# Denominator sums of the last batches redistributed over GpSimd, VectorE and TensorE in the decoder-layer kernel

A Trainium2 kernel in raw Bass, reviewed for correctness before it was run.

## The reference

~~~python
import numpy as np
import jax
import jax.numpy as jnp
def _softmax(x, axis=-1):
    return jax.nn.softmax(x, axis=axis)
def _gelu(x):
    return jax.nn.gelu(x, approximate=True)
def _silu(x):
    return jax.nn.silu(x)
def _sigmoid(x):
    return jax.nn.sigmoid(x)
def _layernorm(x, axis=-1, eps=1e-05):
    m = jnp.mean(x, axis=axis, keepdims=True)
    v = jnp.var(x, axis=axis, keepdims=True)
    return (x - m) / jnp.sqrt(v + eps)
def _scatter_add(tgt, idx, src, axis=0):
    return tgt.at[idx].add(src)
def _segment_sum(src, seg, n):
    return jax.ops.segment_sum(src, seg, n)
kernel_name = 'mk_decoder_preln_d1_seqx_r8_e9bd60'
def setup_inputs(seed: int=0):
    np.random.seed(seed)
    _w = jnp.asarray
    def _rec_inputs():
        import jax
        import jax.numpy as jnp
        _rk = jax.random.key(seed)
        x = -0.0003929 + 0.9999 * jax.random.normal(jax.random.fold_in(_rk, 1), (16, 56, 512), jnp.float32)
        _lenS = 56 - jax.random.randint(jax.random.fold_in(_rk, 7), (16,), 0, max(1, 56 // 4) + 1, jnp.int32)
        _lenS2 = 1500 - jax.random.randint(jax.random.fold_in(_rk, 8), (16,), 0, max(1, 1500 // 4) + 1, jnp.int32)
        _ctx_4096P = jax.random.normal(jax.random.fold_in(_rk, 11), (16, 16, 512), jnp.float32)
        _ctx_4096c = jax.random.dirichlet(jax.random.fold_in(_rk, 511), 0.3 * jnp.ones((16,), jnp.float32), (16, 1500))
        _ctx_4096t = jnp.einsum('bsk,bkd->bsd', _ctx_4096c, _ctx_4096P)
        _ctx_4096t = _ctx_4096t * jax.lax.rsqrt(jnp.mean(jnp.square(_ctx_4096t)) + 1e-12) * 0.953939
        ctx_4096 = 2.81802e-05 + 1.00001 * (_ctx_4096t + 0.3 * jax.random.normal(jax.random.fold_in(_rk, 611), (16, 1500, 512), jnp.float32))
        return (x, ctx_4096)
    x, ctx_4096 = _rec_inputs()
    def _L0_attn_setup():
        import jax, jax.numpy as jnp
        import numpy as np
        B, S, D = (2, 256, 512)
        NH, NKV = (32, 8)
        HD = D // NH
        NREP = NH // NKV
        SCALE = HD ** (-0.5)
        key = jax.random.key(seed)
        kx, kq, kk, kv, ko = jax.random.split(key, 5)
        s = 0.02
        return {'x': jax.random.normal(kx, (B, S, D), dtype=jnp.float32), 'wq': jax.random.normal(kq, (D, NH * HD), dtype=jnp.float32) * s, 'wk': jax.random.normal(kk, (D, NKV * HD), dtype=jnp.float32) * s, 'wv': jax.random.normal(kv, (D, NKV * HD), dtype=jnp.float32) * s, 'wo': jax.random.normal(ko, (NH * HD, D), dtype=jnp.float32) * s}
    _L0_attn_all = _L0_attn_setup()
    _L0_attn_in = {k: v for k, v in _L0_attn_all.items() if k in ('wq', 'wk', 'wv', 'wo')}
    del _L0_attn_all
    def _L0_xattn_setup():
        import jax, jax.numpy as jnp
        import numpy as np
        B, N, NKV = (2, 256, 256)
        E = 512
        H = 16
        HD = E // H
        LQ = E // 8
        LKV = E // 16
        key = jax.random.key(seed)
        ks = jax.random.split(key, 6)
        Q = jax.random.normal(ks[0], (B, N, E), dtype=jnp.float32)
        K = jax.random.normal(ks[1], (B, NKV, E), dtype=jnp.float32)
        Wq_d = jax.random.normal(ks[2], (E, LQ), dtype=jnp.float32) / np.sqrt(E)
        W_qk = jax.random.normal(ks[3], (LQ, H * LKV), dtype=jnp.float32) / np.sqrt(LQ)
        Wkv_d = jax.random.normal(ks[4], (E, LKV), dtype=jnp.float32) / np.sqrt(E)
        Wv_u = jax.random.normal(ks[5], (LKV, H * HD), dtype=jnp.float32) / np.sqrt(LKV)
        return {'Q': Q, 'K': K, 'Wq_d': Wq_d, 'W_qk': W_qk, 'Wkv_d': Wkv_d, 'Wv_u': Wv_u}
    _L0_xattn_all = _L0_xattn_setup()
    _L0_xattn_in = {k: v for k, v in _L0_xattn_all.items() if k in ('Wq_d', 'W_qk', 'Wkv_d', 'Wv_u')}
    del _L0_xattn_all
    def _L0_ffn_setup():
        import jax, jax.numpy as jnp
        import numpy as np
        B, T, D_IN, D_OUT = (8, 256, 512, 512)
        N_LORAS, RANK = (16, 32)
        SCALING = 1.0
        key = jax.random.key(seed)
        ks = jax.random.split(key, 8)
        std = 1.0 / D_IN ** 0.5
        x = jax.random.normal(ks[0], (B, T, D_IN), dtype=jnp.float32)
        idx = jax.random.randint(ks[1], (B,), 0, N_LORAS)
        gate = jax.nn.one_hot(idx, N_LORAS, dtype=jnp.float32)
        kernel = jax.random.normal(ks[2], (D_IN, D_OUT), dtype=jnp.float32) * std
        bias = jnp.zeros((D_OUT,), dtype=jnp.float32)
        lora_A = jax.random.normal(ks[3], (N_LORAS, RANK, D_IN), dtype=jnp.float32) * std
        lora_B = jax.random.normal(ks[4], (N_LORAS, D_OUT, RANK), dtype=jnp.float32) * 0.01
        lora_A_shared = jax.random.normal(ks[5], (RANK, D_IN), dtype=jnp.float32) * std
        lora_B_shared = jax.random.normal(ks[6], (D_OUT, RANK), dtype=jnp.float32) * 0.01
        return {'x': x, 'gate': gate, 'kernel': kernel, 'bias': bias, 'lora_A': lora_A, 'lora_B': lora_B, 'lora_A_shared': lora_A_shared, 'lora_B_shared': lora_B_shared}
    _L0_ffn_all = _L0_ffn_setup()
    _L0_ffn_in = {k: v for k, v in _L0_ffn_all.items() if k in ('gate', 'kernel', 'bias', 'lora_A', 'lora_B', 'lora_A_shared', 'lora_B_shared')}
    del _L0_ffn_all
    return {'x': x, 'ctx_4096': ctx_4096, 'L0_attn_wq': _L0_attn_in['wq'], 'L0_attn_wk': _L0_attn_in['wk'], 'L0_attn_wv': _L0_attn_in['wv'], 'L0_attn_wo': _L0_attn_in['wo'], 'L0_xattn_Wq_d': _L0_xattn_in['Wq_d'], 'L0_xattn_W_qk': _L0_xattn_in['W_qk'], 'L0_xattn_Wkv_d': _L0_xattn_in['Wkv_d'], 'L0_xattn_Wv_u': _L0_xattn_in['Wv_u'], 'L0_ffn_gate': _L0_ffn_in['gate'], 'L0_ffn_kernel': _L0_ffn_in['kernel'], 'L0_ffn_bias': _L0_ffn_in['bias'], 'L0_ffn_lora_A': _L0_ffn_in['lora_A'], 'L0_ffn_lora_B': _L0_ffn_in['lora_B'], 'L0_ffn_lora_A_shared': _L0_ffn_in['lora_A_shared'], 'L0_ffn_lora_B_shared': _L0_ffn_in['lora_B_shared']}
def reference(x, ctx_4096, L0_attn_wq, L0_attn_wk, L0_attn_wv, L0_attn_wo, L0_xattn_Wq_d, L0_xattn_W_qk, L0_xattn_Wkv_d, L0_xattn_Wv_u, L0_ffn_gate, L0_ffn_kernel, L0_ffn_bias, L0_ffn_lora_A, L0_ffn_lora_B, L0_ffn_lora_A_shared, L0_ffn_lora_B_shared):
    import jax
    import jax.numpy as jnp
    def _L0_attn_ref(x, wq, wk, wv, wo):
        import jax, jax.numpy as jnp
        import numpy as np
        B, S, D = (2, 256, 512)
        NH, NKV = (32, 8)
        HD = D // NH
        NREP = NH // NKV
        SCALE = HD ** (-0.5)
        b, s, _ = x.shape
        q = (x @ wq).reshape(b, s, NH, HD)
        k = (x @ wk).reshape(b, s, NKV, HD)
        v = (x @ wv).reshape(b, s, NKV, HD)
        k = jnp.repeat(k, NREP, axis=2)
        v = jnp.repeat(v, NREP, axis=2)
        scores = jnp.einsum('bihd,bjhd->bhij', q, k) * SCALE
        causal = jnp.tril(jnp.ones((s, s), dtype=bool))
        scores = jnp.where(causal, scores, jnp.finfo(scores.dtype).min)
        attn = jax.nn.softmax(scores, axis=-1)
        out = jnp.einsum('bhij,bjhd->bihd', attn, v)
        out = out.reshape(b, s, NH * HD)
        return out @ wo
    def _L0_xattn_ref(Q, K, Wq_d, W_qk, Wkv_d, Wv_u):
        import jax, jax.numpy as jnp
        import numpy as np
        B, N, NKV = (2, 256, 256)
        E = 512
        H = 16
        HD = E // H
        LQ = E // 8
        LKV = E // 16
        b, n, _ = Q.shape
        nkv = K.shape[1]
        C_q = Q @ Wq_d
        C_kv = K @ Wkv_d
        CqWqk = (C_q @ W_qk).reshape(b, n, H, LKV)
        scores = jnp.einsum('bnhl,bkl->bhnk', CqWqk, C_kv) / jnp.sqrt(jnp.asarray(LKV, dtype=Q.dtype))
        attn = jax.nn.softmax(scores, axis=-1)
        V_up = (C_kv @ Wv_u).reshape(b, nkv, H, HD)
        out = jnp.einsum('bhnk,bkhd->bnhd', attn, V_up)
        return out.reshape(b, n, H * HD)
    def _L0_ffn_ref(x, gate, kernel, bias, lora_A, lora_B, lora_A_shared, lora_B_shared):
        import jax, jax.numpy as jnp
        import numpy as np
        B, T, D_IN, D_OUT = (8, 256, 512, 512)
        N_LORAS, RANK = (16, 32)
        SCALING = 1.0
        base_out = jnp.matmul(x, kernel) + bias
        b = gate.shape[0]
        x_flat = x.reshape(b, -1, x.shape[-1])
        A_eff = jnp.einsum('bn,nri->bri', gate, lora_A)
        B_eff = jnp.einsum('bn,nor->bor', gate, lora_B)
        Ax = jnp.einsum('bri,bti->btr', A_eff, x_flat)
        delta_flat = jnp.einsum('bor,btr->bto', B_eff, Ax)
        Ax_s = jnp.einsum('ri,bti->btr', lora_A_shared, x_flat)
        delta_flat = delta_flat + jnp.einsum('or,btr->bto', lora_B_shared, Ax_s)
        delta = delta_flat.reshape(x.shape[:-1] + (kernel.shape[-1],))
        return base_out + (SCALING * delta).astype(base_out.dtype)
    x = x + _L0_attn_ref(_layernorm(x, axis=-1), L0_attn_wq, L0_attn_wk, L0_attn_wv, L0_attn_wo)
    x = x + _L0_xattn_ref(_layernorm(x, axis=-1), ctx_4096, L0_xattn_Wq_d, L0_xattn_W_qk, L0_xattn_Wkv_d, L0_xattn_Wv_u)
    x = x + _L0_ffn_ref(_layernorm(x, axis=-1), L0_ffn_gate, L0_ffn_kernel, L0_ffn_bias, L0_ffn_lora_A, L0_ffn_lora_B, L0_ffn_lora_A_shared, L0_ffn_lora_B_shared)
    return x
_drawn_inputs = setup_inputs
def setup_inputs(seed=0):
    import zlib
    import numpy as np
    out = dict(_drawn_inputs(seed))
    spreads = {'L0_ffn_bias': (0.0, 0.1)}
    factors = {'L0_attn_wq': 6.385, 'L0_attn_wk': 6.392}
    for name, (base, spread) in spreads.items():
        noise = np.random.default_rng([zlib.crc32(name.encode()), seed]).standard_normal(out[name].shape)
        drawn = base * np.exp(spread * noise) if base else spread * noise
        out[name] = jnp.asarray(drawn.astype(out[name].dtype))
    for name, factor in factors.items():
        out[name] = (out[name] * factor).astype(out[name].dtype)
    return out
~~~

## The kernel before

This version passed the check below.

Parts that the change does not touch are left out, as marked.

~~~python
from contextlib import ExitStack
import concourse.bass as bass
from concourse import mybir
F32 = mybir.dt.float32
F32R = mybir.dt.float32r
ALU = mybir.AluOpType
ACT = mybir.ActivationFunctionType
AX = mybir.AxisListType
B, S, D = 16, 56, 512
PAIRS = B // 2
SLOT = 64
CH = D // 128
G, R, HD = 8, 4, 16
H, L = 16, 32
LQ = D // 8
NK = 1500
KT = NK // 4
KC = 125
KG = KT // KC
HN = H * S
HALF = HN // 2
ROWT = HN // 128
KP = NK // 3
PIECES = ROWT * 3
RANK, NL = 32, 16
EPS = 1e-5
NEG = -1e30
PR = 8
STB = 2
MXB = 3
GROUPS = 2 * KG
ADDS = 4 * KG - 1
LOOP_BODIES = 2
FIRST_LOOPED, LAST_LOOPED = 1, 6
IDENT_MADE, MASKS_MADE, PADS_MADE, ALL_MADE = 2, 6, 11, 13
PIECES_IN = [3, 2, 4, 3, 0, 0, 0, 3, 4, 1, 3, 0]
STEPS = [
# ... lines 38 to 50 left out
BANK = {"Ah": (1, 0), "A": (1, 0), "CT": (1, 0), "MT": (0, 1), "T1": 1, "K": 1, "Qh": 0, "Q1": 0,
        "S0": 1, "S1": 0, "S2": 1, "S3": 0, "V": 0, "P0": 1, "P1": 0, "P2": 1, "P3": 0, "O1": 0, "Y": 1,
        "DN": 1, "Wh": 0, "W1": 0, "DT": 1, "YT": 1, "T2": 0, "CQ": 0, "H": 1, "T3": 0,
        "F1": 0, "Fh": 1, "F2": 1}
def steps_of(i, g):
    if i == PAIRS:
        for name in LAST_STEPS.get(g, []):
            yield name, PAIRS - 1
        return
    done = sum(PIECES_IN[g // GROUPS * GROUPS:g + 1])
    done += sum(w for h in range(g // GROUPS * GROUPS, g) for name, w in STEPS[h] if name == "M")
    for name, w in STEPS[g]:
        if name == "M":
            if 2 * i + g // GROUPS < B:
                yield name, range(done, done + w)
            done += w
            continue
        n = {"n": i + 1, "f": i - 1, "a": 2 * i + 1, "b": 2 * i + 2, "m": 2 * i, "o": 2 * i + 1}[w]
        if 0 <= n < (PAIRS if w in "nf" else B):
            yield name, n
LAST_STEPS = {6: ["XC"], 7: ["DN", "Y"], 8: ["DT"], 9: ["YT", "N2"], 10: ["T3"], 11: ["F1", "Fh", "F2"]}
def pieces_within(g):
    done = sum(PIECES_IN[g // GROUPS * GROUPS:g])
    done += sum(w for h in range(g // GROUPS * GROUPS, g) for name, w in STEPS[h] if name == "M")
    return range(done, done + PIECES_IN[g])
def decoder_layer(nc, x, ctx_t, wq, wk, wv, wo, wq_d, w_qk, wkv_d, wv_u, gate_t, kern, bias,
                  lora_a, lora_b, lora_as, lora_bs, out):
    with ExitStack() as stack:
        rates = {}
        def sb(name, shape, dt=F32):
            return stack.enter_context(nc.sbuf_tensor(name, shape, dt))
        def bank(name):
            return stack.enter_context(nc.psum_tensor(name, [128, 512], F32))
        def sem(name, per_pair):
            s = stack.enter_context(nc.semaphore(name))
            rates[s.name] = per_pair * LOOP_BODIES
            return s
        ctx_sb = sb("ctx_sb", [128, 2, CH, NK])
        wq_sb = sb("wq_sb", [128, CH, D])
        wk_sb = sb("wk_sb", [128, CH, 128])
# ... lines 91 to 99 left out
        c_st = sb("c_st", [98, 4, NK], F32R)
        c_nat = sb("c_nat", [KC, 4, KG, 128])
        q_st = sb("q_st", [98, 2, 2, HN], F32R)
        q_hl = sb("q_hl", [128, 2, 2, HN // 4], F32R)
        p_ring = sb("p_ring", [KC, PR, HALF])
        acc = sb("acc", [KC, 2, H, 128])
        ox = sb("ox", [128, H, 2, S])
        p1 = sb("p1", [128, R * G, SLOT])
        p1t = sb("p1t", [128, G // 2, R, 128])
        x_sb = sb("x_sb", [128, 2, D])
# ... lines 110 to 142 left out
        lora_raw = [spare[:, 0:2048], spare[:, 2048:4096]]
        lora_eff = [p_ring[0:64, :, :].rearrange("p a b -> p (a b)"),
                    acc[0:64, :, :, :].rearrange("p a h s -> p (a h s)")]
        st_ps = [bank(f"st_ps{n}") for n in range(STB)]
        mx_ps = [bank(f"mx_ps{n}") for n in range(MXB)]
        pv_ps = bank("pv_ps")
        mi_ps = [bank(f"mi_ps{n}") for n in range(2)]
        a_eff = nc.dram_tensor("a_eff", [PAIRS, D, RANK], F32).ap()
        b_eff = nc.dram_tensor("b_eff", [PAIRS, RANK, D], F32).ap()
# ... lines 152 to 166 left out
        m_in = [sem(f"m_in{n}", 32) for n in range(2)]
        q_in = [sem(f"q_in{n}", 0) for n in range(2)]
        for s in q_in:
            rates[s.name] = 16 * 12
        y_out = sem("y_out", 32)
        pool_c = sem("pool_c", 0)
        dve_c = sem("dve_c", 0)
        lora_ps = sem("lora_ps", 0)
        lora_sb = sem("lora_sb", 0)
        ln = [sem("ln0", 3), sem("ln1", 4), sem("ln2", 5)]
        ln_eps = [sem(f"ln_eps{n}", 1) for n in range(3)]
        x3_base = sem("x3_base", 1)
        ln_pow = [sem(f"ln_pow{n}", 1) for n in range(3)]
        st_done = sem("st_done", 48)
        exp_done = sem("exp_done", 48)
        pv_done = sem("pv_done", 12)
        ox_sb = sem("ox_sb", 4)
        acc_done = sem("acc_done", 4 * ADDS)
        mx_done = sem("mx_done", 2 * PIECES)
        red_done = sem("red_done", 2 * PIECES)
        nm_step = sem("nm_step", 2 * 3)
        ps = {}
        for name in BANK:
            if name[-1] == "h":
                continue
            ps[name] = sem("ps_" + name, 2 if name in ("A", "CT", "MT") else 1)
        t1_sb = sem("t1_sb", 1)
        k_sb = sem("k_sb", 2)
        v_sb = sem("v_sb", 4)
        q1_sb = sem("q1_sb", 1)
        s1_sb = sem("s1_sb", 4)
        soft = sem("soft", 4)
        soft_e = sem("soft_e", 2)
        soft_n = sem("soft_n", 6)
        pt_sb = sem("pt_sb", 4)
        o1_sb = sem("o1_sb", 1)
        t2_sb = sem("t2_sb", 1)
# ... lines 204 to 217 left out
        def step_bank(name, n):
            if n == PAIRS - 1 and name in ("DN", "DT"):
                return mx_ps[int(name == "DT")]
            b = BANK[name]
            return mi_ps[b[n % 2] if isinstance(b, tuple) else b]
        def lora_bank(q):
            return [*st_ps, *mx_ps, pv_ps][q % 6]
        block = stack.enter_context(nc.Block())
        def counter(at):
# ... lines 227 to 240 left out
        def _(sp):
# ... lines 242 to 248 left out
            def load_x(n):
                if n >= 2:
                    sp.wait_ge(ln[1], due(ln[1], 4 * (n - 2) + 1))
                for h in range(2):
                    dma(x_sb[h * SLOT:h * SLOT + S, n % 2, :], x[pair_index(n), h]).then_inc(x_in[n % 2], 16)
            def load_ctx(b):
                if b >= 2:
# ... lines 256 to 286 left out
            def store_y(n):
                sp.wait_ge(f2_sb, due(f2_sb, n + 1))
                for h in range(2):
                    dma(out[pair_index(n), h], x3n[h * SLOT:h * SLOT + S, :]).then_inc(y_out, 16)
            sp.wait_ge(dve_c, due(dve_c, 1))
            load_x(0)
# ... lines 293 to 304 left out
            for half in range(2):
                dma(wqk_sb[half * LQ:(half + 1) * LQ, :], w_qk).then_inc(w_cross, 16)
            for t in range(4):
                dma(wvu_sb[t * L:(t + 1) * L, :], wv_u).then_inc(w_cross, 16)
# ... lines 309 to 336 left out
            run_bodies(sp, at, body)
            sp.wait_ge(y_out, due(y_out, 32 * PAIRS + 16))
        @block.tensor
        def _(pe):
# ... lines 341 to 343 left out
            def four_transposes(bank_, src):
                for c in range(4):
                    last = pe.transpose(bank_[:, c * 128:(c + 1) * 128], src[:, c * 128:(c + 1) * 128], ident[:, :])
                return last
            def queries(o, heads):
                for r in heads:
                    for c in range(CH):
                        last = mm(o[:, r * 128:(r + 1) * 128], wq_sb[:, c, r * 128:(r + 1) * 128],
                                  xnt[:, c, :], start=(c == 0), stop=(c == CH - 1))
                return last
            def latents(o, slot, chunks):
                for c in chunks:
                    for t in range(4):
# ... lines 357 to 359 left out
            def step(name, n, i=0, g=0):
# ... lines 361 to 424 left out
                elif name == "CQ":
                    pe.wait_ge(t2_sb, due(t2_sb, n + 1))
                    for c in range(CH // 2):
                        for half in range(2):
                            k = half * (CH // 2) + c
                            last = mm(o[half * LQ:(half + 1) * LQ, 0:128], wqd_sb[:, k, :], xnt[:, k, :],
                                      start=(c == 0), stop=(c == CH // 2 - 1))
                elif name == "H":
# ... lines 433 to 435 left out
                    for j in range(4):
                        for t in range(4):
                            head = 4 * t + j
                            last = mm(o[t * L:(t + 1) * L, j * 2 * S:(j + 1) * 2 * S],
                                      wqk_sb[:, head * L:(head + 1) * L],
                                      cqt[:, :].rearrange("p (b s) -> p b s", b=2)[:, :, 0:S], start=True, stop=True)
                elif name == "Ah":
                    if n % 2 == 0 and n:
                        pe.wait_ge(s1_sb, due(s1_sb, 2 * n + 3))
                    pe.wait_ge(ctx_in[slot], due(ctx_in[slot], 16 * (n // 2 + 1)))
                    latents(o, slot, (0, 1))
                    return
                elif name == "A":
                    last = latents(o, slot, (2, 3))
                elif name == "CT":
                    pe.wait_ge(a_f, due(a_f, n + 1))
                    for k in range(KG):
                        last = pe.transpose(o[0:KC, k * 128:(k + 1) * 128], ct_f[:, k * KC:(k + 1) * KC], ident[:, :])
                elif name == "MT":
                    if n % 2 == 0 and n + 2 < B:
                        pe.wait_ge(s1_sb, due(s1_sb, 2 * n + 8))
                    if n == B - 2:
                        pe.wait_ge(ct_sb, due(ct_sb, B))
                    if n % 2 and n + 1 < B:
                        pe.wait_ge(qh_lo, due(qh_lo, n // 2 + 2))
                    pe.wait_ge(nm_step, due(nm_step, 3 * n + 3))
                    last = pe.transpose(o[0:2 * ROWT, 0:128],
                                        nm_hl[:, :, :].rearrange("p a j -> p (a j)").bitcast(F32), ident[:, :])
                elif name == "Y":
                    if n + 2 >= PAIRS:
                        pe.wait_ge(f2_sb, due(f2_sb, n))
                    pe.wait_ge(ox_sb, due(ox_sb, 4 * n + 4))
                    for h in range(H):
                        t, q = h % 4, h // 4
                        last = mm(o[t * 32:(t + 1) * 32, q * 2 * S:(q + 1) * 2 * S], wvu_sb[:, h * L:(h + 1) * L],
                                  ox[:, h, :, :].rearrange("p b s -> p (b s)"), start=True, stop=True)
                elif name == "DN" and n == PAIRS - 1:
                    pe.wait_ge(acc_done, due(acc_done, 2 * ADDS * (B - 1)))
                    for t in range(4):
                        last = mm(o[t * L:(t + 1) * L, :].rearrange("p (q b s) -> p q b s", q=4, b=2)[:, :, 0, 0:S],
                                  ones[0:KC, :], acc[:, slot, t:H:4, 0:S], start=True, stop=True)
                elif name == "DN":
                    pe.wait_ge(yu_sb, due(yu_sb, n + 1))
                    pe.wait_ge(acc_done, due(acc_done, 4 * ADDS * (n + 1)))
                    for t in range(4):
                        last = mm(o[t * L:(t + 1) * L, :], ones[0:KC, :], acc[:, slot, t:H:4, :], start=True, stop=True)
                elif name == "DT":
                    pe.wait_ge(dn_sb, due(dn_sb, n + 1))
                    last = four_transposes(o, den)
                elif name == "YT":
                    pe.wait_ge(r_sb, due(r_sb, n + 1))
                    pe.wait_ge(yu_sb, due(yu_sb, n + 1))
                    last = four_transposes(o, y_t[:, :, :].rearrange("p q s -> p (q s)"))
                elif name == "T3":
                    if n + 2 == PAIRS:
                        pe.wait_ge(mt_sb, due(mt_sb, B - 1))
                    pe.wait_ge(ln[2], due(ln[2], 5 * n + 5))
                    last = four_transposes(o, x3n)
                elif name == "F1":
                    pe.wait_ge(t3_sb, due(t3_sb, n + 1))
                    pe.wait_ge(ab_in, due(ab_in, 32 * (n + 1)))
                    for c in range(CH):
                        last = mm(o[0:2 * RANK, 0:128], a_sb[:, c, :], xnt[:, c, :],
                                  start=(c == 0), stop=(c == CH - 1))
                elif name == "Fh":
                    if 2 * n + 3 < B:
                        pe.wait_ge(mt_sb, due(mt_sb, 2 * n + 4))
                    for c in range(CH // 2):
                        mm(o[:, :], xnt[:, c, :], kern_sb[:, c, :], start=(c == 0), stop=False)
                    return
                elif name == "F2":
                    for c in range(CH // 2, CH):
                        mm(o[:, :], xnt[:, c, :], kern_sb[:, c, :], start=False, stop=False)
                    pe.wait_ge(f1_sb, due(f1_sb, n + 1))
                    last = mm(o[:, :], ax_t[:, :], b_sb[:, :], start=False, stop=True)
                last.then_inc(ps[name], 1)
            def scores(b, g, t):
                unit = b * 24 + g * 4 + t
                half, k = g // KG, g % KG
                if g == 0 and t == 0:
                    pe.wait_ge(m_in[b % 2], due(m_in[b % 2], 32 * (b // 2 + 1)))
                if unit >= STB:
                    pe.wait_ge(exp_done, due(exp_done, unit - STB + 1))
                mm(st_ps[unit % STB][0:KC, 0:HALF], c_st[:, b % 4, t * KT + k * KC:t * KT + (k + 1) * KC],
                   q_st[:, b // 2 % 2, b % 2, half * HALF:(half + 1) * HALF],
                   start=True, stop=True).then_inc(st_done, 1)
            def sums(b, g):
                half, k = g // KG, g % KG
                pe.wait_ge(exp_done, due(exp_done, b * 24 + g * 4 + 4))
                if g == 0:
                    pe.wait_ge(ct_sb, due(ct_sb, b + 1))
                if k == 0 and b * 2 + half:
                    pe.wait_ge(ox_sb, due(ox_sb, b * 2 + half))
                for t in range(4):
                    unit = b * 24 + g * 4 + t
                    last = mm(pv_ps[t * L:(t + 1) * L, 0:HALF], c_nat[:, b % 4, k, t * L:(t + 1) * L],
                              p_ring[:, unit % PR, :], start=(k == 0), stop=(k == KG - 1))
                last.then_inc(pv_done, 1)
            def last_counts(g):
                b, half, k = B - 1, g // KG, g % KG
                pe.wait_ge(exp_done, due(exp_done, b * 24 + g * 4 + 4))
                if g == 0:
                    pe.wait_ge(red_done, due(red_done, B * PIECES))
                for u in range(4):
                    ring = p_ring[:, (b * 24 + g * 4 + u) % PR, :].rearrange("p (q t s) -> p t q s", q=2, t=4)
                    for t in range(4):
                        cells = mx_ps[0][t * L:(t + 1) * L, :].rearrange("p (q b s) -> p q b s", q=4, b=2)
                        mm(cells[:, half * 2:half * 2 + 2, 1, 0:S], ones[0:KC, :], ring[:, t, :, :],
                           start=(k == 0 and u == 0), stop=(k == KG - 1 and u == 3))
            def maxima(b, p):
                j, k = p // 3, p % 3
                if p == 0:
                    pe.wait_ge(cst_in[b % 4], due(cst_in[b % 4], 16 * 12 * (b // 4 + 1)))
                    pe.wait_ge(q_in[b // 2 % 2], due(q_in[b // 2 % 2], 16 * 12 * (b // 4 + 1)))
                if b * PIECES + p >= MXB:
                    pe.wait_ge(red_done, due(red_done, b * PIECES + p - MXB + 1))
                mm(mx_ps[(b * PIECES + p) % MXB][:, 0:KP], q_st[0:96, b // 2 % 2, b % 2, j * 128:(j + 1) * 128],
                   c_st[0:96, b % 4, k * KP:(k + 1) * KP], start=True, stop=True).then_inc(mx_done, 1)
            def lora_factors(since, until):
                pe.wait_ge(raw_in, due(raw_in, 16 * 3))
                pe.wait_ge(dve_c, due(dve_c, 4))
                for q in range(since, until):
                    if q >= 6:
                        pe.wait_ge(lora_sb, due(lora_sb, q - 5))
                    mm(lora_bank(q)[0:64, :], gkron[:, :, :].rearrange("p i e -> p (i e)"),
                       lora_raw[q // 4][:, q % 4 * 512:(q % 4 + 1) * 512], start=True, stop=True)\
                        .then_inc(lora_ps, 1)
            pe.wait_ge(pool_c, due(pool_c, IDENT_MADE))
# ... lines 564 to 580 left out
            pe.wait_ge(pool_c, due(pool_c, PADS_MADE))
            for name in ("CQ", "H"):
                step(name, 0)
            pe.wait_ge(w_ffn, due(w_ffn, 16 * 3))
            pe.wait_ge(y_out, due(y_out, 16))
            pe.wait_ge(lora_sb, due(lora_sb, 8))
            pe.wait_ge(pool_c, due(pool_c, ALL_MADE))
            def body(i):
                for g in range(2 * GROUPS):
                    part, gg = g // GROUPS, g % GROUPS
                    bs, bm = 2 * i - 1 + part, 2 * i + part
                    todo = pieces_within(g) if bm < B else []
                    bl, gl = (bs, gg - 1) if gg else (bs - 1, GROUPS - 1)
                    for t in range(4):
                        if 0 <= bs < B:
                            scores(bs, gg, t)
                        for p in todo[t:t + 1]:
                            maxima(bm, p)
                        if t == 1 and bl == B - 1:
                            last_counts(gl)
                        if t == 1 and 0 <= bl < B:
                            sums(bl, gl)
                    for name, n in steps_of(i, g):
                        step(name, n, i, g)
            run_bodies(pe, at, body)
        @block.scalar
        def _(act):
            at = [None]
            due = counter(at)
            def copy(dst, src, scale=1.0):
                return act.activation(dst, src, ACT.Copy, scale=scale)
            def step(name, n, i=0, g=0):
                if name == "XC":
                    act.wait_ge(ln[1], due(ln[1], 4 * n + 4))
                    if n + 2 >= PAIRS:
                        act.wait_ge(f2_sb, due(f2_sb, n))
                    copy(x3[:, :], x2_sb[:, n % 2, :]).then_inc(x3_base, 1)
                    return
                if name not in ("T1", "V", "Q1", "P0", "P1", "P2", "P3", "SE0", "SE1", "O1", "T2", "CQ", "H", "A",
                                "CT", "MT", "Y", "DN", "T3", "F1"):
                    return
                if name in ("SE0", "SE1"):
                    k = int(name[2])
                    rows = p1[:, k * 2 * G:(k + 1) * 2 * G, 0:S]
                    act.wait_ge(soft, due(soft, 4 * n + 2 * k + 2))
                    act.activation(rows, rows, ACT.Exp).then_inc(soft_e, 1)
                    return
                o = step_bank(name, n)
                act.wait_ge(ps[name], due(ps[name], n + 1))
                if name == "T1":
                    copy(xnt[:, :, :].rearrange("p c s -> p (c s)"), o[:, :]).then_inc(t1_sb, 1)
                elif name == "V":
                    for b in range(2):
                        for h in range(2):
                            src = o[b * SLOT:(b + 1) * SLOT, 0:128].rearrange("p (g e d) -> p g e d", g=4, e=2)
                            copy(vhat[h * 64:(h + 1) * 64, b, :, h * HD:(h + 1) * HD], src[:, :, h, :])\
                                .then_inc(v_sb, 1)
# ... lines 638 to 649 left out
                elif name == "H":
                    if n >= 2:
                        act.wait_ge(st_done, due(st_done, 24 * (2 * n - 2)))
                    if n:
                        act.wait_ge(q_in[(n - 1) % 2], due(q_in[(n - 1) % 2], 16 * 12 * ((n - 1) // 2 + 1)))
                    copy(q_hl[:, 0, :, :].rearrange("p b (j s) -> p b j s", s=S),
                         o[:, 0:448].rearrange("p (j b s) -> p b j s", j=4, b=2)).then_inc(qh_hi, 1)
                elif name == "A":
                    if n:
                        act.wait_ge(a_lo, due(a_lo, n))
                    copy(ct_f[:, :], o[:, 0:KT]).then_inc(a_f, 1)
                elif name == "CT":
                    copy(c_nat[:, n % 4, :, :].rearrange("p k l -> p (k l)"), o[0:KC, 0:KG * 128])\
                        .then_inc(ct_sb, 1)
                elif name == "MT":
                    if n:
                        act.wait_ge(m_in[(n - 1) % 2], due(m_in[(n - 1) % 2], 32 * ((n - 1) // 2 + 1)))
                    copy(m_t[:, :], o[0:2 * ROWT, 0:128]).then_inc(mt_sb, 1)
                elif name == "Y":
                    copy(y_t[:, :, :].rearrange("p q (b s) -> p q b s", b=2)[:, :, :, 0:S],
                         o[:, 0:448].rearrange("p (q b s) -> p q b s", q=4, b=2)).then_inc(yu_sb, 1)
                elif name == "DN":
                    copy(den[:, :].rearrange("p (q b s) -> p q b s", q=4, b=2)[:, :, :, 0:S],
                         o[:, :].rearrange("p (q b s) -> p q b s", q=4, b=2)[:, :, :, 0:S]).then_inc(dn_sb, 1)
                elif name == "T3":
                    copy(xnt[:, :, :].rearrange("p c s -> p (c s)"), o[:, :]).then_inc(t3_sb, 1)
                elif name == "F1":
                    copy(ax_t[0:2 * RANK, :], o[0:2 * RANK, 0:128]).then_inc(f1_sb, 1)
            def exponentials(b, g):
                half = g // KG
                for t in range(4):
                    unit = b * 24 + g * 4 + t
                    act.wait_ge(st_done, due(st_done, unit + 1))
                    old = unit - PR
                    if old >= 0:
                        act.wait_ge(pv_done, due(pv_done, old // 4 + 1))
                        if old < (B - 1) * 24:
                            act.wait_ge(acc_done, due(acc_done, old // 12 * ADDS + max(old % 12, 1)))
                    act.activation(p_ring[:, unit % PR, :], st_ps[unit % STB][0:KC, 0:HALF], ACT.Exp,
                                   scale=float(L) ** -0.5).then_inc(exp_done, 1)
            def out_of_sums(b, half):
                act.wait_ge(pv_done, due(pv_done, b * 6 + half * KG + KG))
                if b % 2 == 0 and half == 0 and b:
                    act.wait_ge(ps["Y"], due(ps["Y"], b // 2))
                copy(ox[:, half * 8:half * 8 + 8, b % 2, :],
                     pv_ps[:, 0:HALF].rearrange("p (h s) -> p h s", h=8)).then_inc(ox_sb, 1)
            act.wait_ge(dve_c, due(dve_c, 2))
            def lora_out(since, until):
                for q in range(since, until):
                    act.wait_ge(lora_ps, due(lora_ps, q + 1))
                    copy(lora_eff[q // 4][:, q % 4 * 512:(q % 4 + 1) * 512], lora_bank(q)[0:64, :])\
                        .then_inc(lora_sb, 1)
            for name in ("T1", "Q1", "SE0", "SE1", "A", "V", "CT"):
                step(name, 0)
            lora_out(0, 6)
            for name in ("P0", "P1", "P2", "P3", "O1"):
                step(name, 0)
            lora_out(6, 8)
            act.wait_ge(lora_sb, due(lora_sb, 8))
            for k, dst in enumerate((a_eff, b_eff)):
                act.dma_start(dst.rearrange("i (e f) r -> (i e) (f r)", e=8), lora_eff[k][:, 0:2048])\
                    .then_inc(eff_out, 16)
            for name in ("T2", "CQ", "H"):
                step(name, 0)
            act.wait_ge(eff_out, due(eff_out, 32))
            def body(i):
                for g in range(2 * GROUPS):
                    part, gg = g // GROUPS, g % GROUPS
                    bs = 2 * i - 1 + part
                    if 0 <= bs < B:
                        exponentials(bs, gg)
                    bl, gl = (bs, gg - 1) if gg else (bs - 1, GROUPS - 1)
                    if 0 <= bl < B and gl % KG == KG - 1:
                        out_of_sums(bl, gl // KG)
                    for name, n in steps_of(i, g):
                        step(name, n, i, g)
            run_bodies(act, at, body)
        @block.vector
        def _(ve):
            at = [None]
            due = counter(at)
            def statistics(which, n, src):
# ... lines 732 to 736 left out
                ve.bn_aggr(mv[:, which, :], stats[:, which, 0:6]).then_inc(s, 1)
            def normalise(which, n, src, dst):
                ve.wait_ge(ln_pow[which], due(ln_pow[which], n + 1))
                ve.tensor_scalar(dst, src, mv[:, which, 0:1], rstd[:, which, 1:2], ALU.subtract, ALU.mult)\
                    .then_inc(ln[which], 1)
            def step(name, n, i=0, g=0):
# ... lines 743 to 747 left out
                if name == "L0":
                    ve.wait_ge(x_in[slot], due(x_in[slot], 32 * (n // 2 + 1)))
                    statistics(0, n, x_sb[:, slot, :])
                elif name == "N0":
# ... lines 752 to 785 left out
                elif name == "W1":
                    if n >= 2:
                        ve.wait_ge(x3_base, due(x3_base, n - 1))
                    ve.tensor_tensor(x2_sb[:, slot, :], o[:, :], x_sb[:, slot, :], ALU.add).then_inc(ln[1], 1)
                    ve.wait_ge(ln[1], due(ln[1], 4 * n + 1))
                    statistics(1, n, x2_sb[:, slot, :])
                elif name == "H":
                    ve.wait_ge(qh_hi, due(qh_hi, n + 1))
# ... lines 794 to 799 left out
                elif name == "YT":
# ... lines 801 to 806 left out
                    ve.wait_ge(x3_base, due(x3_base, n + 1))
                    ve.tensor_tensor(x3[:, :], x3n[:, :], x3[:, :], ALU.add).then_inc(ln[2], 1)
                    ve.wait_ge(ln[2], due(ln[2], 5 * n + 2))
                    statistics(2, n, x3[:, :])
                elif name == "F2":
                    ve.tensor_tensor(x3n[:, :], o[:, :], x3[:, :], ALU.add).then_inc(f2_sb, 1)
            def softmax(n, k):
                rows = p1[:, k * 2 * G:(k + 1) * 2 * G, 0:S]
                most = sm[:, 0, k * 2 * G:(k + 1) * 2 * G]
                ve.wait_ge(s1_sb, due(s1_sb, 4 * n + 2 * k + 2))
                ve.tensor_reduce(most, rows, AX.X, ALU.max).then_inc(soft, 1)
                ve.wait_ge(soft, due(soft, 4 * n + 2 * k + 1))
                ve.tensor_tensor(rows, rows, most.unsqueeze(2).to_broadcast([128, 2 * G, S]), ALU.subtract)\
                    .then_inc(soft, 1)
            def softmax_end(n, k):
                rows = p1[:, k * 2 * G:(k + 1) * 2 * G, 0:S]
                total, inverse = (sm[:, j, k * 2 * G:(k + 1) * 2 * G] for j in (1, 2))
                ve.wait_ge(soft_e, due(soft_e, 2 * n + k + 1))
                ve.tensor_reduce(total, rows, AX.X, ALU.add).then_inc(soft_n, 1)
                ve.wait_ge(soft_n, due(soft_n, 6 * n + 3 * k + 1))
                ve.reciprocal(inverse, total).then_inc(soft_n, 1)
                ve.wait_ge(soft_n, due(soft_n, 6 * n + 3 * k + 2))
                ve.tensor_tensor(rows, rows, inverse.unsqueeze(2).to_broadcast([128, 2 * G, S]), ALU.mult)\
                    .then_inc(soft_n, 1)
            def reduce_piece(b, p):
                unit = b * PIECES + p
                ve.wait_ge(mx_done, due(mx_done, unit + 1))
                ve.tensor_reduce(mx_p[:, p:p + 1], mx_ps[unit % MXB][:, 0:KP], AX.X, ALU.max).then_inc(red_done, 1)
            def negated_maxima(b):
                ve.wait_ge(red_done, due(red_done, (b + 1) * PIECES))
                ve.tensor_reduce(nm[:, :], mx_p[:, :].rearrange("p (j k) -> p j k", k=3), AX.X, ALU.max, negate=True)\
                    .then_inc(nm_step, 1)
                ve.wait_ge(nm_step, due(nm_step, 3 * b + 1))
                if b:
                    ve.wait_ge(ps["MT"], due(ps["MT"], b))
                ve.tensor_copy(nm_hl[:, 0, :], nm[:, :]).then_inc(nm_step, 1)
                ve.wait_ge(nm_step, due(nm_step, 3 * b + 2))
                ve.tensor_tensor(nm_hl[:, 1, :], nm[:, :], nm_hl[:, 0, :].bitcast(F32), ALU.subtract)\
                    .then_inc(nm_step, 1)
            ve.memset(x_sb[:, :, :], 0.0).then_inc(dve_c, 1)
            ve.memset(vhat[:, :, :, :], 0.0)
            ve.memset(eps_col[:, :], EPS)
            ve.memset(minus_half[:, :], -0.5).then_inc(dve_c, 1)
            step("L0", 0)
            step("N0", 0)
            ve.wait_ge(pool_c, due(pool_c, IDENT_MADE))
            ve.tensor_reduce(gmask[:, :], ident[:, :].rearrange("p (g d) -> p g d", d=HD), AX.X, ALU.add)
            ve.tensor_reduce(e8[:, :], ident[:, :].rearrange("p (a e) -> p e a", e=8), AX.X, ALU.add)\
                .then_inc(dve_c, 1)
            ve.wait_ge(dve_c, due(dve_c, 3))
            step("K", 0)
            ve.wait_ge(pool_c, due(pool_c, MASKS_MADE))
            for name in ("S0", "S1", "S2", "S3"):
                step(name, 0)
            ve.wait_ge(raw_in, due(raw_in, 16 * 3))
            ve.tensor_tensor(gkron[:, :, :], g8[:, :].unsqueeze(2).to_broadcast([128, PAIRS, 8]),
                             e8[:, :].unsqueeze(1).to_broadcast([128, PAIRS, 8]), ALU.mult).then_inc(dve_c, 1)
            for name in ("SM0", "SM1", "SN0", "SN1", "AS"):
                step(name, 0)
            for name in ("W1", "N1", "H"):
                step(name, 0)
            def body(i):
                for g in range(2 * GROUPS):
                    part, gg = g // GROUPS, g % GROUPS
                    bm = 2 * i + part
                    if bm < B:
                        for p in pieces_within(g):
                            reduce_piece(bm, p)
                    for name, n in steps_of(i, g):
                        step(name, n, i, g)
            run_bodies(ve, at, body)
        @block.gpsimd
        def _(po):
            at = [None]
            due = counter(at)
            def add_up(b, half, since=1, until=ADDS):
                if 0 <= b < B:
                    base = (b * 2 + half) * ADDS
                    dst = acc[:, b // 2 % 2, half * 8:(half + 1) * 8, b % 2 * SLOT:b % 2 * SLOT + S]
                for k in range(since, until + 1):
                    if 0 <= b < B:
                        unit = (b * 2 + half) * 12 + k
                        po.wait_ge(exp_done, due(exp_done, unit + 1))
                        if k == 1:
                            first = p_ring[:, (unit - 1) % PR, :].rearrange("p (h s) -> p h s", s=S)
                        else:
                            po.wait_ge(acc_done, due(acc_done, base + k - 1))
                            first = dst
                        po.tensor_tensor(dst, first, p_ring[:, unit % PR, :].rearrange("p (h s) -> p h s", s=S),
                                         ALU.add).then_inc(acc_done, 1)
            def power(which, n):
                if not 0 <= n < PAIRS:
                    return
                po.wait_ge(ln[which], due(ln[which], (3 * n + 2, 4 * n + 3, 5 * n + 4)[which]))
                po.tensor_tensor(rstd[:, which, 0:1], mv[:, which, 1:2], eps_col[:, :], ALU.add)\
                    .then_inc(ln_eps[which], 1)
                po.wait_ge(ln_eps[which], due(ln_eps[which], n + 1))
# ... lines 904 to 911 left out
            make(po.affine_select(out=ident[:, :], in_=ident[:, :], compare_op=ALU.not_equal, fill=1.0,
                                  base=0, pattern=[[-1, 128]], channel_multiplier=1))
            assert made[0] == IDENT_MADE
            po.wait_ge(dve_c, due(dve_c, 2))
            power(0, 0)
            make(po.memset(cmask[:, :], 0.0))
            for h in range(2):
                half_mask = cmask[h * SLOT:(h + 1) * SLOT, :]
                make(po.affine_select(out=half_mask, in_=half_mask, compare_op=ALU.is_ge, fill=NEG, base=0,
                                      pattern=[[-1, S]], channel_multiplier=1))
            make(po.memset(p1[:, :, S:SLOT], 0.0))
            assert made[0] == MASKS_MADE
            make(po.memset(ones[:, :], 1.0))
            make(po.memset(y_t[:, :, :], 0.0))
            make(po.memset(ax_t[64:96, :], 1.0))
# ... lines 927 to 945 left out
def kernel(**inputs):
# ... lines 947 to 971 left out
    for name, value in arrays.items():
        value = np.ascontiguousarray(value)
        feed[f"in_{name}"] = value
        ins[name] = nc.dram_tensor(f"in_{name}", value.shape, mybir.dt.from_np(value.dtype), kind="ExternalInput").ap()
    out = nc.dram_tensor("out_y", (PAIRS, 2, S, D), F32, kind="ExternalOutput").ap()
# ... lines 977 to 980 left out
~~~

## The change

The cross-attention softmax denominators are running sums of the exponentials in `p_ring`, which GpSimd adds into `acc`. To shorten the tail, three late half-batches, `DVE_HALVES`, move to VectorE with a semaphore of their own, `acc_dve`. The final half-batch, `PE_HALF`, stays with TensorE as ones-matmuls straight into PSUM. The helpers `pool_adds` and `dve_adds` restate the waits in ScalarE, TensorE and GpSimd, and the last `DN` step now also reduces the first half of batch 15 from `acc`.

~~~diff
--- before.py
+++ after.py
@@ -68,8 +68,14 @@
         n = {"n": i + 1, "f": i - 1, "a": 2 * i + 1, "b": 2 * i + 2, "m": 2 * i, "o": 2 * i + 1}[w]
         if 0 <= n < (PAIRS if w in "nf" else B):
             yield name, n
 LAST_STEPS = {6: ["XC"], 7: ["DN", "Y"], 8: ["DT"], 9: ["YT", "N2"], 10: ["T3"], 11: ["F1", "Fh", "F2"]}
+DVE_HALVES = [(B - 3, 1), (B - 2, 1), (B - 1, 0)]
+PE_HALF = (B - 1, 1)
+def pool_adds(b, half):
+    return ADDS * (b * 2 + half - sum(h < (b, half) for h in DVE_HALVES))
+def dve_adds(b, half):
+    return ADDS * sum(h < (b, half) for h in DVE_HALVES)
 def pieces_within(g):
     done = sum(PIECES_IN[g // GROUPS * GROUPS:g])
     done += sum(w for h in range(g // GROUPS * GROUPS, g) for name, w in STEPS[h] if name == "M")
     return range(done, done + PIECES_IN[g])
@@ -181,8 +187,9 @@
         exp_done = sem("exp_done", 48)
         pv_done = sem("pv_done", 12)
         ox_sb = sem("ox_sb", 4)
         acc_done = sem("acc_done", 4 * ADDS)
+        acc_dve = sem("acc_dve", 0)
         mx_done = sem("mx_done", 2 * PIECES)
         red_done = sem("red_done", 2 * PIECES)
         nm_step = sem("nm_step", 2 * 3)
         ps = {}
@@ -469,15 +476,20 @@
                         t, q = h % 4, h // 4
                         last = mm(o[t * 32:(t + 1) * 32, q * 2 * S:(q + 1) * 2 * S], wvu_sb[:, h * L:(h + 1) * L],
                                   ox[:, h, :, :].rearrange("p b s -> p (b s)"), start=True, stop=True)
                 elif name == "DN" and n == PAIRS - 1:
-                    pe.wait_ge(acc_done, due(acc_done, 2 * ADDS * (B - 1)))
-                    for t in range(4):
-                        last = mm(o[t * L:(t + 1) * L, :].rearrange("p (q b s) -> p q b s", q=4, b=2)[:, :, 0, 0:S],
-                                  ones[0:KC, :], acc[:, slot, t:H:4, 0:S], start=True, stop=True)
+                    pe.wait_ge(acc_done, due(acc_done, pool_adds(B, 0)))
+                    pe.wait_ge(acc_dve, due(acc_dve, dve_adds(B, 0)))
+                    for b, heads in ((0, H), (1, H // 2)):
+                        for t in range(4):
+                            cells = o[t * L:(t + 1) * L, :].rearrange("p (q b s) -> p q b s", q=4, b=2)
+                            last = mm(cells[:, 0:heads // 4, b, 0:S], ones[0:KC, :],
+                                      acc[:, slot, t:heads:4, b * SLOT:b * SLOT + S], start=True, stop=True)
                 elif name == "DN":
                     pe.wait_ge(yu_sb, due(yu_sb, n + 1))
-                    pe.wait_ge(acc_done, due(acc_done, 4 * ADDS * (n + 1)))
+                    pe.wait_ge(acc_done, due(acc_done, pool_adds(2 * n + 2, 0)))
+                    if n == PAIRS - 2:
+                        pe.wait_ge(acc_dve, due(acc_dve, dve_adds(2 * n + 2, 0)))
                     for t in range(4):
                         last = mm(o[t * L:(t + 1) * L, :], ones[0:KC, :], acc[:, slot, t:H:4, :], start=True, stop=True)
                 elif name == "DT":
                     pe.wait_ge(dn_sb, due(dn_sb, n + 1))
@@ -530,12 +542,12 @@
                     unit = b * 24 + g * 4 + t
                     last = mm(pv_ps[t * L:(t + 1) * L, 0:HALF], c_nat[:, b % 4, k, t * L:(t + 1) * L],
                               p_ring[:, unit % PR, :], start=(k == 0), stop=(k == KG - 1))
                 last.then_inc(pv_done, 1)
-            def last_counts(g):
-                b, half, k = B - 1, g // KG, g % KG
+            def last_counts(b, g):
+                half, k = g // KG, g % KG
                 pe.wait_ge(exp_done, due(exp_done, b * 24 + g * 4 + 4))
-                if g == 0:
+                if k == 0:
                     pe.wait_ge(red_done, due(red_done, B * PIECES))
                 for u in range(4):
                     ring = p_ring[:, (b * 24 + g * 4 + u) % PR, :].rearrange("p (q t s) -> p t q s", q=2, t=4)
                     for t in range(4):
@@ -595,10 +607,10 @@
                         if 0 <= bs < B:
                             scores(bs, gg, t)
                         for p in todo[t:t + 1]:
                             maxima(bm, p)
-                        if t == 1 and bl == B - 1:
-                            last_counts(gl)
+                        if t == 1 and (bl, gl // KG) == PE_HALF:
+                            last_counts(bl, gl)
                         if t == 1 and 0 <= bl < B:
                             sums(bl, gl)
                     for name, n in steps_of(i, g):
                         step(name, n, i, g)
@@ -682,10 +694,13 @@
                     act.wait_ge(st_done, due(st_done, unit + 1))
                     old = unit - PR
                     if old >= 0:
                         act.wait_ge(pv_done, due(pv_done, old // 4 + 1))
-                        if old < (B - 1) * 24:
-                            act.wait_ge(acc_done, due(acc_done, old // 12 * ADDS + max(old % 12, 1)))
+                        added = (old // 24, old // 12 % 2)
+                        if added in DVE_HALVES:
+                            act.wait_ge(acc_dve, due(acc_dve, dve_adds(*added) + max(old % 12, 1)))
+                        elif added != PE_HALF:
+                            act.wait_ge(acc_done, due(acc_done, pool_adds(*added) + max(old % 12, 1)))
                     act.activation(p_ring[:, unit % PR, :], st_ps[unit % STB][0:KC, 0:HALF], ACT.Exp,
                                    scale=float(L) ** -0.5).then_inc(exp_done, 1)
             def out_of_sums(b, half):
                 act.wait_ge(pv_done, due(pv_done, b * 6 + half * KG + KG))
@@ -827,8 +842,24 @@
                 ve.reciprocal(inverse, total).then_inc(soft_n, 1)
                 ve.wait_ge(soft_n, due(soft_n, 6 * n + 3 * k + 2))
                 ve.tensor_tensor(rows, rows, inverse.unsqueeze(2).to_broadcast([128, 2 * G, S]), ALU.mult)\
                     .then_inc(soft_n, 1)
+            def add_up(b, g):
+                half = g // KG
+                dst = acc[:, b // 2 % 2, half * 8:(half + 1) * 8, b % 2 * SLOT:b % 2 * SLOT + S]
+                for t in range(4):
+                    unit = b * 24 + g * 4 + t
+                    k = unit % 12
+                    if k == 0:
+                        continue
+                    ve.wait_ge(exp_done, due(exp_done, unit + 1))
+                    if k == 1:
+                        first = p_ring[:, (unit - 1) % PR, :].rearrange("p (h s) -> p h s", s=S)
+                    else:
+                        ve.wait_ge(acc_dve, due(acc_dve, dve_adds(b, half) + k - 1))
+                        first = dst
+                    ve.tensor_tensor(dst, first, p_ring[:, unit % PR, :].rearrange("p (h s) -> p h s", s=S),
+                                     ALU.add).then_inc(acc_dve, 1)
             def reduce_piece(b, p):
                 unit = b * PIECES + p
                 ve.wait_ge(mx_done, due(mx_done, unit + 1))
                 ve.tensor_reduce(mx_p[:, p:p + 1], mx_ps[unit % MXB][:, 0:KP], AX.X, ALU.max).then_inc(red_done, 1)
@@ -873,16 +904,21 @@
                         for p in pieces_within(g):
                             reduce_piece(bm, p)
                     for name, n in steps_of(i, g):
                         step(name, n, i, g)
+                    bl, gl = (bm - 1, gg - 1) if gg else (bm - 2, GROUPS - 1)
+                    if (bl, gl // KG) in DVE_HALVES:
+                        add_up(bl, gl)
             run_bodies(ve, at, body)
         @block.gpsimd
         def _(po):
             at = [None]
             due = counter(at)
             def add_up(b, half, since=1, until=ADDS):
+                if (b, half) in DVE_HALVES:
+                    return
                 if 0 <= b < B:
-                    base = (b * 2 + half) * ADDS
+                    base = pool_adds(b, half)
                     dst = acc[:, b // 2 % 2, half * 8:(half + 1) * 8, b % 2 * SLOT:b % 2 * SLOT + S]
                 for k in range(since, until + 1):
                     if 0 <= b < B:
                         unit = (b * 2 + half) * 12 + k
~~~

## The check

The check is the build for the chip, then a run in the instruction-level simulator with its race detector on. The run must end, and the outputs must be finite and agree with the reference within bounds. The ways it can end:

A. it passes
B. a data race: two accesses to the same memory (SBUF, PSUM or DRAM) that nothing orders, a PSUM bank conflict among them
C. a semaphore race: a wait that different increments can meet, or an increment or clear that is not ordered with a wait and can change what the wait sees
D. deadlock or hang: instructions wait on each other for ever, whether the build finds the cycle, the simulator stops, or the run times out
E. NaN or inf turns up in an output or on the way
F. wrong values: finite, but they differ from the reference by more than the check allows
G. a read of memory that was never written or still holds another tile's data, or an access out of bounds
H. the build refuses the kernel: no space, an operand or instruction that the hardware rules do not allow, or a check of the builder such as low-precision accumulation
I. the chip stops the program with an error

## The review, before the run

The constants are KG = 3, GROUPS = 6, ADDS = 11, B = 16. There are 32 half-batches. `DVE_HALVES` is (13,1), (14,1), (15,0), and `PE_HALF` is (15,1).

**`acc_done` counts (riskiest).** GpSimd is the only engine that increments it, 11 times per half.
- In the old version GpSimd must have covered exactly b = 0..14, which is 30 halves or 330 increments. The old last `DN` waited for `2 * ADDS * (B - 1)` = 330. The old ScalarE guard `if old < (B - 1) * 24` held back no `p_ring` overwrite for batch 15. GpSimd reads of batch 15 would therefore have raced with ScalarE, yet that version passed with the race detector on.
- GpSimd's new early return can only remove halves. It now drops (13,1) and (14,1), leaving 28 halves and 308 increments in total.
- `pool_adds(b, half)` subtracts only `DVE_HALVES` and does not know about `PE_HALF`. For batches up to 14 it is right. The base of (14,0) is 11·(28−1) = 297, and `DN(6)` waits for `pool_adds(14, 0)` = 297, which is reached.
- The last `DN` waits `due(acc_done, pool_adds(B, 0))` = 11·(32−3) = 319. That counts (15,1) as a GpSimd half, but TensorE sums it in `last_counts` and never touches `acc_done`. The value stops at 308. The right bound would be `pool_adds(*PE_HALF)` = 11·(31−3) = 308.
- TensorE then stops at `DN(7)` in body 8, g = 7. ScalarE waits for `ps["DN"]`, VectorE for later steps, and the sync engine for `y_out`. Nothing else raises `acc_done`.

The GpSimd body is not shown, so its exclusion of batch 15 is inferred from the old waits.

**`acc_dve` counts.** VectorE does 3·11 = 33 adds, and `dve_adds(B, 0)` = 33. `DN(6)` needs `dve_adds(14, 0)` = 11, which is met by (13,1). Safe.

**VectorE placement.**
- (13,1) runs at body 7, g = 4, 5, 6.
- (14,1) runs at body 7, g = 10, 11 and body 8, g = 0.
- (15,0) runs at body 8, g = 1, 2, 3.

All of these lie outside the looped bodies 1..6, so the zero rate of `acc_dve` does no harm.

**`p_ring` reuse.** ScalarE waits for `dve_adds(*added) + max(old % 12, 1)`, which is the add that consumes that slot. Exponentials at g need VectorE's adds from the end of g−1, so no cycle is visible here. For `PE_HALF`, `pv_done` suffices because `last_counts` precedes `sums` on TensorE.

**`acc` hazards.** VectorE waits on `exp_done` before each add. That orders it behind the scores and the earlier `DN` reads on TensorE, and behind the earlier GpSimd adds. In-place adds wait for `dve_adds(b, half) + k - 1`. The VectorE and GpSimd regions are disjoint. Safe.

**PSUM `mx_ps[0]`.** `last_counts` still waits for all reductions, now at `k == 0`. It finishes its group at body 8, g = 6, before `DN`. A later `start=True` clears bits and leaves data, as the Trainium skill's page on PSUM states, so the (15,1) cells survive. `DN` writes b = 0 for q = 0..3 and b = 1 for q = 0..1, so every cell the copy reads is written.

**Shapes.** `t:heads:4` gives 4 or 2 heads, matching `cells[:, 0:heads // 4, b, 0:S]`. The fp32 adds are the same kind as before, so numerics are not a concern.

The place that deserves the least trust is the `acc_done` wait in the last `DN`.

Chances: A 5%, B 3%, C 1%, D 88%, E 0.5%, F 1%, G 0.5%, H 0.5%, I 0.5%.

Forecast: D

## The result

The version deadlocked.

~~~text
DeadlockException: Deadlock detected!
simulate(): machine quiescent with 12 timeline(s) still parked — deadlock:
  core 0 I-2754: parked on SemWait { wait: SyncWait { sync_type: semaphore, id: 139, ant_name: Some("acc_done"), wait_mode: sem_ge_imm, wait_value: Some(319), wait_reg: None }, receive_overhead_ns: 12 }
  core 0 I-401: parked on SemWait { wait: SyncWait { sync_type: semaphore, id: 195, ant_name: Some("f2_sb"), wait_mode: sem_ge_imm, wait_value: Some(8), wait_reg: None }, receive_overhead_ns: 0 }
  core 0 I-4312: parked on SemWait { wait: SyncWait { sync_type: semaphore, id: 161, ant_name: Some("ps_DN"), wait_mode: sem_ge_imm, wait_value: Some(8), wait_reg: None }, receive_overhead_ns: 8 }
  core 0 I-4314: parked on DeviceAcquire { device: Engine { engine: Activation, component: WAIT_STAGE }, role: OTHER, parts: DeviceParts { mask: 65535, mode: 0 } }
  core 0 I-4316: parked on DeviceAcquire { device: Engine { engine: Activation, component: WAIT_STAGE }, role: OTHER, parts: DeviceParts { mask: 65535, mode: 0 } }
  core 0 I-4318: parked on DeviceAcquire { device: Engine { engine: Activation, component: WAIT_STAGE }, role: OTHER, parts: DeviceParts { mask: 65535, mode: 0 } }
  core 0 I-5398: parked on SemWait { wait: SyncWait { sync_type: semaphore, id: 163, ant_name: Some("ps_DT"), wait_mode: sem_ge_imm, wait_value: Some(8), wait_reg: None }, receive_overhead_ns: 7 }
  core 0 I-5401: parked on DeviceAcquire { device: Engine { engine: DVE, component: WAIT_STAGE }, role: OTHER, parts: DeviceParts { mask: 65535, mode: 0 } }
  core 0 I-6255: parked on SemWait { wait: SyncWait { sync_type: semaphore, id: 127, ant_name: Some("ln2"), wait_mode: sem_ge_imm, wait_value: Some(39), wait_reg: None }, receive_overhead_ns: 35 }
  core 0 I-6257: parked on DeviceAcquire { device: Engine { engine: Pool, component: WAIT_STAGE }, role: OTHER, parts: DeviceParts { mask: 65535, mode: 0 } }
  core 0 I-6260: parked on DeviceAcquire { device: Engine { engine: Activation, component: WAIT_STAGE }, role: OTHER, parts: DeviceParts { mask: 65535, mode: 0 } }
  core 0 I-6262: parked on DeviceAcquire { device: Engine { engine: Pool, component: WAIT_STAGE }, role: OTHER, parts: DeviceParts { mask: 65535, mode: 0 } }
  The program has branches, so an instruction said to be still to come may never run.
  Core 0: PE is stuck at I-2754 (EventSemaphore, just before kernel.py:485): acc_done (Sem139) is 308 and must be >= 319. Everything found on this core that adds to it has run; PL I-6249 (TensorTensor, kernel.py:931) is the last in program order.
[cut]
~~~

## The repair

A later version passed the same check. Against the failing version:

~~~diff
--- before.py
+++ after.py
@@ -66,19 +66,19 @@
             done += w
             continue
         n = {"n": i + 1, "f": i - 1, "a": 2 * i + 1, "b": 2 * i + 2, "m": 2 * i, "o": 2 * i + 1}[w]
         if 0 <= n < (PAIRS if w in "nf" else B):
             yield name, n
 LAST_STEPS = {6: ["XC"], 7: ["DN", "Y"], 8: ["DT"], 9: ["YT", "N2"], 10: ["T3"], 11: ["F1", "Fh", "F2"]}
 DVE_HALVES = [(B - 3, 1), (B - 2, 1), (B - 1, 0)]
 PE_HALF = (B - 1, 1)
 def pool_adds(b, half):
-    return ADDS * (b * 2 + half - sum(h < (b, half) for h in DVE_HALVES))
+    return ADDS * (b * 2 + half - sum(h < (b, half) for h in DVE_HALVES + [PE_HALF]))
 def dve_adds(b, half):
     return ADDS * sum(h < (b, half) for h in DVE_HALVES)
 def pieces_within(g):
     done = sum(PIECES_IN[g // GROUPS * GROUPS:g])
     done += sum(w for h in range(g // GROUPS * GROUPS, g) for name, w in STEPS[h] if name == "M")
     return range(done, done + PIECES_IN[g])
 def decoder_layer(nc, x, ctx_t, wq, wk, wv, wo, wq_d, w_qk, wkv_d, wv_u, gate_t, kern, bias,
                   lora_a, lora_b, lora_as, lora_bs, out):
     with ExitStack() as stack:
~~~

## Why

The fault is a wait for more increments than the program makes. It is not a cycle.

In the last `DN`, TensorE runs `pe.wait_ge(acc_done, due(acc_done, pool_adds(B, 0)))`. The helper is `return ADDS * (b * 2 + half - sum(h < (b, half) for h in DVE_HALVES))`. With `ADDS` = 4·3 − 1 = 11 and `B` = 16 it gives 11·(32 − 3) = 319. That treats 29 of the 32 half-batches as GpSimd's.

GpSimd does 28. The three in `DVE_HALVES` increment `acc_dve`. The fourth, `PE_HALF = (B - 1, 1)`, is summed by TensorE in `last_counts`, which increments nothing. 28·11 = 308, which is the value the tool reports: "acc_done (Sem139) is 308 and must be >= 319". It adds "Everything found on this core that adds to it has run", so no pending add could make up the missing 11, which is exactly one half-batch.

The code order is as follows.
- On TensorE, `LAST_STEPS` puts `DN` of pair 7 at g = 7 of body 8. Its wait precedes its matmuls and the increment of `ps["DN"]`. `DT` (g = 8), `YT` (g = 9) and `F2` (g = 11) come later.
- On GpSimd the adds that feed `acc_done` are finished. It stands at `ln2` >= 39, which is 5·7 + 4, the wait of `power(2, 7)`.
- TensorE is therefore the first waiter, and its holder has nothing left to give.

The other parked instructions follow from that.
- ScalarE waits for `ps_DN` >= 8.
- VectorE waits for `ps_DT` >= 8, which TensorE would raise only after `DN`.
- GpSimd waits for `ln2`, whose increments VectorE makes in its later steps.
- I-401 waits for `f2_sb` >= 8, which matches `store_y(7)` and its `due(f2_sb, n + 1)`.

The version before the change waited for `2 * ADDS * (B - 1)` = 330, which was all 30 halves of batches 0 to 14. The new helper subtracts the three halves that VectorE now adds. It lost the fact that batch 15's second half was never GpSimd's. The ScalarE branch `elif added != PE_HALF:` does make that exception; `pool_adds` does not.

The repair is one line: the sum runs over `DVE_HALVES + [PE_HALF]`. `pool_adds(B, 0)` becomes 11·(32 − 4) = 308. The extra term counts only when (15, 1) < (b, half), so among the calls shown only that wait changes. `DN` of pair 6 still waits for `pool_adds(14, 0)` = 11·(28 − 1) = 297, and the GpSimd bases and ScalarE thresholds for batches up to 14 stay as they were.

This is a cure. 308 is the count after GpSimd's last add, so `DN` still reads `acc` only after every GpSimd add has completed. The `acc_dve` wait beside it, 3·11 = 33, still orders the VectorE adds. The repaired version passed the same check, race detector included, and its diff has no other changed line.

Part of the GpSimd body is left out, so the code printed does not show how it skips batch 15's second half. The total of 308 shows that it makes only 28 halves' worth of increments. No run shows whether moving the halves shortens the tail.

## On a chip

A chip would hang too: the wait needs 319 and the code makes only 308 increments of `acc_done`. This rests on the count in the code and the tool message, and on the Trainium skill's "Debugging Trainium Hangs", which lists an unsatisfiable semaphore wait among the causes of kernel hangs. No chip run is shown.

## The review in hindsight

The review was right in letter, place and numbers. The deciding step was to count `acc_done` from the incrementing side, 28 halves and 308, and set that against `pool_adds(B, 0)` = 319. The GpSimd calls were not fully printed. The review inferred GpSimd's share from the old wait `2 * ADDS * (B - 1)` and the old ScalarE guard, and marked this as an inference; the tool's 308 bears it out.

Its proposed bound, `pool_adds(*PE_HALF)` = 308, equals the value the repair computes, though that exact form is not run.

One detail is off: it has the sync engine waiting for `y_out`. The parked wait is on `f2_sb` >= 8, which matches `store_y(7)`. The final `y_out` wait comes after `run_bodies` and was not reached. This does not affect the cause.

## What to carry to other kernels

When work is split over engines, give each share its own count and check that the shares add up to the whole: here 28 + 3 + 1 = 32 half-batches. A helper that turns "everything before this point" into a semaphore value must leave out every share that does not increment that semaphore, including one that signals nothing. Evaluate such a helper at its end point, here `pool_adds(B, 0)`, and compare it with the total of increments; the interior values can all be right while the last one is too high.
